# A change to a kernel

A Trainium2 kernel in raw Bass. Each change is traced through the code before it is run; then its result is given, and at the end why.

## The inputs

The reference program's inputs, by name, type and shape:

~~~text
L0_attn_x: float32 [16, 256, 256]
L0_attn_nu_log: float32 [32]
L0_attn_theta_log: float32 [32]
L0_attn_B_re: float32 [32, 256]
L0_attn_B_im: float32 [32, 256]
L0_attn_C_re: float32 [256, 32]
L0_attn_C_im: float32 [256, 32]
L0_attn_D: float32 [256]
L0_ffn_proj1: float32 [1024, 256]
L0_ffn_proj1_bias: float32 [1024]
L0_ffn_proj2: float32 [256, 1024]
L0_ffn_proj2_bias: float32 [256]
L0_ffn_gate_w: float32 [256, 8]
L1_attn_Wq: float32 [256, 3072]
L1_attn_Wkv_a: float32 [256, 128]
L1_attn_kv_norm_w: float32 [64]
L1_attn_Wkv_b: float32 [64, 4096]
L1_attn_Wo: float32 [2048, 256]
L1_ffn_base_w: float32 [256, 256]
L1_ffn_base_b: float32 [256]
L1_ffn_router_w: float32 [8, 256]
L1_ffn_router_b: float32 [8]
L1_ffn_lora_A: float32 [8, 256, 16]
L1_ffn_lora_B: float32 [8, 16, 256]
~~~

## The kernel

This version passes the check below. Parts that the changes do not touch are left out, as marked.

~~~python
from contextlib import ExitStack
import numpy as np
import concourse.bass as bass
from concourse import mybir
F32 = mybir.dt.float32
F32R = mybir.dt.float32r
I32 = mybir.dt.int32
ALU = mybir.AluOpType
ACT = mybir.ActivationFunctionType
AX = mybir.AxisListType
NB = 16
T = 256
D = 256
NH = 16
NT = NB * T // 128
# ... lines 16 to 18 left out
SCALE = 1.0 / float(np.sqrt(192))
BIG = 1e30
OFF_D, OFF_B2, OFF_BB, OFF_RB, OFF_KW, OFF_END = 0, 256, 512, 768, 776, 840
class Program:
# ... lines 23 to 28 left out
    def put(self, engine, name, waits, *instructions):
        step = 16 if engine == "D" else 1
        key = f"{name}_{engine}"
        if key not in self.sems:
            self.sems[key] = self.ctx.enter_context(self.nc.semaphore(key))
            self.count[key] = 0
        self.count[key] += step
        self.queue[engine].append((list(waits), instructions, key, step))
        return key, self.count[key]
    def run(self, engine, e):
        seen = {}
        for waits, instructions, key, step in self.queue[engine]:
            for k, v in waits:
# ... lines 42 to 47 left out
class Ring:
    def __init__(self, buffers):
        self.buffers = buffers
        self.readers = [[] for _ in buffers]
        self.n = 0
    def take(self):
        i = self.n % len(self.buffers)
        self.n += 1
        assert self.readers[i] is not None, "taken again before its readers were named"
        r, self.readers[i] = self.readers[i], None
        return i, self.buffers[i], r
    def free(self, i, *readers):
        self.readers[i] = list(readers)
class Turns:
    def __init__(self, count, first):
        self.count = count
        self.first = first
        self.named = {}
    def readers(self, n):
# ... lines 67 to 73 stand in the diff
        p = Program(nc, ctx)
        put = p.put
        def sb(name, shape, dt=F32, where=ctx):
            return where.enter_context(nc.sbuf_tensor(name, shape, dt))
        X = sb("X", [128, NT, D])
        CONST = sb("CONST", [128, 128 + 256 + 128 + 2])
        ident = CONST[:, 0:128]
# ... lines 81 to 83 left out
        sinT = [CONST[:, 448 + 32 * q:448 + 32 * q + 32] for q in range(2)]
        sgn = CONST[:, 512:513]
        sgnc = CONST[:, 513:514]
# ... lines 87 to 94 stand in the diff
        LB = sb("LB", [128, D])
        l0 = ExitStack()
        stage = [sb(f"stage{i}", [128, 2048], F32, l0) for i in range(3)]
# ... lines 98 to 100 left out
        w2h = sb("w2h", [128, 8, D], F32R, l0)
        w2l = sb("w2l", [128, 8, D], F32R, l0)
# ... lines 103 to 105 left out
        RR = sb("RR", [128, D], F32, l0)
# ... lines 107 to 120 left out
        z0 = sb("z0", [128, 4, D], F32, l0)
        th0 = sb("th0", [128, 2, D], F32, l0)
# ... lines 123 to 127 left out
        ri0 = sb("ri0", [128, 4], I32, l0)
        l0.close()
        l1 = ExitStack()
# ... lines 131 to 140 stand in the diff
        lv = sb("lv", [128, 10, 2], F32, l1)
        st1 = sb("st1", [128, 2, 6], F32, l1)
        mv1 = sb("mv1", [128, 2, 2], F32, l1)
        rs1 = sb("rs1", [128, 5, 2], F32, l1)
# ... lines 145 to 167 stand in the diff
        def load(name, dst, src, waits=()):
            return put("D", name, waits, lambda e: e.dma_start(dst, src))
        d_x = [None] * NC
        def load_x(c):
            d_x[c] = load(f"x{c}", X[:, 4 * c:4 * c + 4, :].rearrange("p a b -> p (a b)"),
                          x[:, 4 * c * D:(4 * c + 4) * D])
        d_nuth = load("nuth", par[:, 0:2], nuth)
        load_x(0)
        d_const = load("const", CONST[:, :], consts)
        d_w1 = load("w1", stage[0][:, :], w1t)
        d_b1 = load("b1", B1[:, :], b1c)
        d_w2 = load("w2", stage[1][:, :], w2t)
# ... lines 180 to 183 left out
        d_wqr = load("wqr", stage[2][:, :], wqr)
        for c in range(2, NC):
            load_x(c)
        def split(waits, src, hi, lo, name):
            a = put("S", name + "h", waits, lambda e: e.activation(hi, src, ACT.Copy))
            b = put("V", name + "l", [*waits, a],
# ... lines 190 to 194 left out
        def rsqrt(waits, v, eps, name, t, ti, eng="V"):
            full, y, a, half = t[:, 0, :], t[:, 4, :], t[:, 1, :], t[:, 3, :]
            put(eng, name, waits, lambda e: e.tensor_scalar(half, v, eps, -0.5, ALU.add, ALU.mult))
# ... lines 198 to 200 left out
            src = ti.bitcast(F32)
            yield
            for n in range(3):
# ... lines 204 to 213 left out
                src = dst
# ... lines 215 to 220 left out
        def ts(dst, src, a, b, o1, o2=ALU.bypass):
# ... lines 222 to 261 left out
        def tables():
# ... lines 263 to 270 left out
            def reduce(c, k, r, w):
                c = vp([c], ts(k, r, 0.15915494309189535, MAGIC, ALU.mult, ALU.add))
                c = vp([c], ts(k, k, MAGIC, None, ALU.subtract))
                for part in (6.28125, 0.0019340515136718750, 1.2556659146932927e-06):
                    c = vp([c], ts(w, k, part, None, ALU.mult))
                    c = vp([c], tt(r, r, w, ALU.subtract))
                return c
            c = yield from ready(reduce(c, turns, col(3), col(25)))
            c = put("V", "par", [c], *[ts(col(32 + i), col(3), float(2 ** i), None, ALU.mult)
                                       for i in range(8)])
            c = yield from ready(reduce(c, col(40, 8), r, col(48, 8)))
            PI = 3.1415925
            ab = col(40, 8)
            c = vp([c], ts(r, r, PI, -PI, ALU.min, ALU.max))
            c = vp([c], ts(ab, r, -1.0, None, ALU.mult))
            c = vp([c], tt(ab, r, ab, ALU.max))
# ... lines 287 to 294 stand in the diff
            c = vp([c], tt(w8, w8, v8, ALU.add))
            c = vp([c], ts(w8, w8, -0.5, 1.5, ALU.mult, ALU.add))
            c = vp([c], tt(s8, s8, w8, ALU.mult))
# ... lines 298 to 300 left out
            yield
            for i in range(8):
                n, ps, pc = 2 ** i, col(48 + i), col(56 + i)
                put("V", "par", [c], lambda e, n=n, ps=ps: e.tensor_scalar(
                    g1[:, 0:n], tsn[:, 0:n], ps, None, ALU.mult))
                a = put("V", "par", [], lambda e, n=n, ps=ps: e.tensor_scalar(
                    g2[:, 0:n], tc[:, 0:n], ps, None, ALU.mult))
                put("V", "par", [a], lambda e, n=n, pc=pc: e.scalar_tensor_tensor(
                    tc[:, n:2 * n], tc[:, 0:n], pc, g1[:, 0:n], ALU.mult, ALU.subtract))
                c = put("V", "par", [], lambda e, n=n, pc=pc: e.scalar_tensor_tensor(
                    tsn[:, n:2 * n], tsn[:, 0:n], pc, g2[:, 0:n], ALU.mult, ALU.add))
# ... lines 312 to 322 left out
        free2 = {i: [] for i in range(3)}
        free_stk = {0: [], 1: []}
        def weights_1(n):
            sl = slice(512 * n, 512 * n + 512)
            k_w1.append(split([d_w1], st3[:, :, sl], w1h[:, :, sl], w1l[:, :, sl], "w1s"))
            free2[0] = list(k_w1[-1])
        def weights_2(n):
            sl = slice(4 * n, 4 * n + 4)
            k_w2.append(split([d_w2], st8[:, sl, :], w2h[:, sl, :], w2l[:, sl, :], "w2s"))
            free2[1] = list(k_w2[-1])
        def weights_b():
            k_b.extend(split([d_bt], stk[:, 0, 0:256].rearrange("p (k n) -> p k n", k=2),
                             bh[:, :, :], bl[:, :, :], "bs"))
            free_stk[0] = list(k_b)
# ... lines 337 to 342 left out
        xt_r = [[], []]
# ... lines 344 to 368 left out
        def three(dst, wh, wl, mh, ml, first, last, skip=False):
            out_ = []
            for j, (a, b) in enumerate(((wl, mh), (wh, ml), (wh, mh))):
                out_.append(lambda e, a=a, b=b, j=j: e.matmul(
                    dst, a, b, start=(first and j == 0), stop=(last and j == 2), skip_group_check=skip))
            return out_
# ... lines 375 to 377 left out
        def l0_scan(c):
            nonlocal g_prev
            q = c % 2
            i, bk, free = ubank.take()
            m = []
            for k in range(2):
                m += three(bk[:, :], bh[:, k, :], bl[:, k, :], xh[q][:, k, :], xl[q][:, k, :], k == 0, k == 1)
            u = put("T", "bu", [*k_b, *k_xt[c], *free], *m)
            ks = []
            for b in range(2):
                r = slice(64 * b, 64 * b + 64)
                s = slice(256 * b, 256 * b + 256)
                ks.append(put("V", "rot", [u, *k_tab, *g_prev], lambda e, r=r, s=s: e.tensor_tensor(
                    g1[r, :], bk[0:64, s], tci[r, :], ALU.mult)))
                ks.append(put("V", "rot", [], lambda e, r=r, s=s: e.tensor_tensor(
                    g2[r, :], bk[64:128, s], tsi[r, :], ALU.mult)))
            ubank.free(i, ks[-1])
            a = put("V", "rot", [ks[-1]], lambda e: e.tensor_tensor(g1[:, :], g1[:, :], g2[:, :], ALU.add))
            a = put("V", "rot", [a], lambda e: e.tensor_tensor_scan(gs[:, :], par[:, 5:6].broadcast_to([128, T]), g1[:, :], 0.0,
                                                                    ALU.mult, ALU.add))
            zs = []
            for b in range(2):
                r = slice(64 * b, 64 * b + 64)
                w = [a, *z_r[b]]
                put("V", "rot", w, lambda e, r=r, b=b: e.tensor_tensor(
                    Z[b][0:64, :], gs[r, :], tc[r, :], ALU.mult))
                zs.append(put("V", "rot", [], lambda e, r=r, b=b: e.tensor_tensor(
# ... lines 405 to 410 stand in the diff
        def l0_y(c, b):
            q = c % 2
            i, bk, free = ybank.take()
            y = put("T", "y", [z_k[c][b], *free], *[
                lambda e, j=j: e.matmul(bk[:, 256 * j:256 * j + 256], Z[b][:, 128 * j:128 * j + 128],
                                        RR[:, :], start=True, stop=True) for j in range(2)])
            z_r[b] = [y]
            db = VEC[:, OFF_D:OFF_D + D].unsqueeze(1).broadcast_to([128, 2, D])
            s0 = xn[q]
            g = put("G", "dx", [k_xn[c], d_vec, *turned[c]], lambda e: e.tensor_tensor(
                s0[:, 2 * b:2 * b + 2, :], s0[:, 2 * b:2 * b + 2, :], db, ALU.mult))
            v = put("V", "sy", [y, g], lambda e: e.tensor_tensor(
                s0[:, 2 * b:2 * b + 2, :], bk[:, :].rearrange("p (a d) -> p a d", a=2),
                s0[:, 2 * b:2 * b + 2, :], ALU.add))
            ybank.free(i, v)
            s_tok[b] = v
            return g
# ... lines 428 to 431 left out
        def l0_up(c, hb):
# ... lines 433 to 435 left out
            sl = slice(128 * hb, 128 * hb + 128)
# ... lines 437 to 450 left out
        def l0_down(c, hb):
# ... lines 452 to 454 left out
            for t in range(4):
                dst = obank[t // 2][:, 256 * (t % 2):256 * (t % 2) + 256]
                sl = slice(128 * t, 128 * t + 128)
# ... lines 458 to 464 left out
        def l0_out(c, t):
# ... lines 466 to 468 left out
            for b in range(2):
                sl = slice(2 * b, 2 * b + 2)
                bb = VEC[:, OFF_B2:OFF_B2 + D].unsqueeze(1).broadcast_to([128, 2, D])
                z = put("V", "z0", [t, d_vec, *z_prev[b]], lambda e, b=b, sl=sl: e.tensor_tensor(
                    z0[:, sl, :], obank[b][:, :].rearrange("p (a d) -> p a d", a=2), bb, ALU.add))
                z_free.append(z)
            for b in range(2):
                sl = slice(2 * b, 2 * b + 2)
                xs = slice(4 * c + 2 * b, 4 * c + 2 * b + 2)
                th = put("S", "th0", [z_free[b], *th_prev], lambda e, sl=sl: e.activation(
                    th0[:, :, :], z0[:, sl, :], ACT.Tanh, scale=0.5))
                a = put("V", "x1", [th], lambda e, sl=sl: e.scalar_tensor_tensor(
                    z0[:, sl, :], th0[:, :, :], 1.0, z0[:, sl, :], ALU.add, ALU.mult))
                th_prev = [a]
                a = put("V", "x1", [a, s_tok[b]], lambda e, sl=sl: e.tensor_tensor(
                    s0[:, sl, :], s0[:, sl, :], z0[:, sl, :], ALU.mult))
                a = put("V", "x1", [a], lambda e, sl=sl, xs=xs: e.scalar_tensor_tensor(
                    X[:, xs, :], s0[:, sl, :], 0.5, X[:, xs, :], ALU.mult, ALU.add))
                z_prev[b] = [a]
            x1_k[c] = a
# ... lines 489 to 502 stand in the diff
            d_wn[g] = [load(f"wn{g}", stage[s][:, :], wqn[:, g * 2048:(g + 1) * 2048], free2[s]),
                       load(f"wk{g}", stk[:, g, :], wkbt[:, g * 512:(g + 1) * 512], free_stk[g])]
        def w_nope(g, k):
            i, bk, free = wbank.take()
            wn = stage[g][:, :].rearrange("p (h d) -> p h d", h=8)
            t = put("T", "wn", [*d_wn[g], *free], *[
# ... lines 509 to 516 stand in the diff
            wbank.free(i, a, b)
            free2[g] = [t]
            free_stk[g] = [t]
            k_w[("n", g, k)] = [a, b]
        d_wo = {}
        def load_o(g):
            d_wo[g] = [load(f"wo{g}", stage[g][:, :], wo[:, g * 2048:(g + 1) * 2048], free2[g]),
                       load(f"wv{g}", stk[:, g, :], wvbt[:, g * 512:(g + 1) * 512], free_stk[g])]
        def w_o(g, i2):
            i, bk, free = wbank.take()
            wv = stage[g][:, :].rearrange("p (h d) -> p h d", h=8)
# ... lines 528 to 558 left out
                    toks.append(put("G", "rt", [d_const], lambda e, q=q, j=j: e.tensor_copy(
                        rope_c[:, q, j, :], cosT[q])))
                    toks.append(put("G", "rt", [], lambda e, q=q, j=j: e.tensor_scalar(
                        rope_s[:, q, j, :], sinT[q], 1.0 if j == 0 else -1.0, 1.0, ALU.mult, ALU.mult)))
            return toks[-1]
        k_rt = rope_tables()
# ... lines 565 to 573 left out
        }
        end0, endw = [], []
        tb = pj = wbank
# ... lines 577 to 590 stand in the diff
        def copy(eng, name, waits, dst, src):
            if eng == "S":
                return put("S", name, waits, lambda e: e.activation(dst, src, ACT.Copy))
            return put("V", name, waits, lambda e: e.tensor_copy(dst, src))
        r_qt, r_z = (Turns(2, lambda n: end0) for _ in range(2))
        r_w = Turns(3, lambda n: end0)
        r_kt, r_yx = (Turns(3, lambda n: endw if n < 2 else end0) for _ in range(2))
        r_kv = Turns(4, lambda n: endw if n < 2 else end0)
# ... lines 599 to 604 stand in the diff
                    *[lambda e, i=i: e.bn_stats(st1[:, i, :], X[:, 2 * b + i, :]) for i in range(2)])
            yield
            a = put("V", "bn1", [a], *[lambda e, i=i: e.bn_aggr(mv1[:, i, :], st1[:, i, :])
                                       for i in range(2)])
            yield
            a = yield from rsqrt([a], mv1[:, :, 1], LN_EPS, "ln1", rs1, ri1[:, :])
            k = put("V", "yn", [a, *r_yn.readers(b)], *[
                lambda e, i=i: e.tensor_scalar(yn[q][:, i, :], X[:, 2 * b + i, :], mv1[:, i, 0:1],
                                               rs1[:, 4, i:i + 1], ALU.subtract, ALU.mult)
                for i in range(2)])
            r_ln.free(b, k)
            B[b] = {"yn": k, "qt": {}}
        def l1_turn(b):
# ... lines 618 to 623 left out
            src = bk[:, :].rearrange("p (k n) -> p k n", k=2)
            hi, lo = yh[b % 3][:, :, :], yl[b % 3][:, :, :]
# ... lines 626 to 633 left out
        def l1_misc(b, t):
            nonlocal bs_free
            q = b % 2
            sl = slice(128 * t, 128 * t + 128)
# ... lines 638 to 643 left out
            c_ = put("S", "mi", [a, *r_mlt.readers(b)], lambda e: e.activation(
                ML[:, t, :], bk[:, 0:264], ACT.Copy))
            pj.free(i, c_)
            m = []
            for k in range(2):
                m += three(bsk[:, 256 * t:256 * t + 256], yh[b % 3][:, k, sl], yl[b % 3][:, k, sl],
# ... lines 650 to 652 left out
            B[b][("mi", t)] = c_
        def vk(c, f, name="kv"):
            return put("V", name, c, f)
        def l1_kv(b):
# ... lines 657 to 667 stand in the diff
            a = vk(w, lambda e: e.tensor_tensor(sq[:, :, :], cl, cl, ALU.mult))
            yield
            a = vk([a], lambda e: e.tensor_reduce(lv[:, 0, :], sq[:, :, :], AX.X, ALU.add))
            a = vk([a], lambda e: e.tensor_scalar(lv[:, 1, :], lv[:, 0, :], 1.0 / 64, None, ALU.mult))
            yield
            a = yield from rsqrt([a], lv[:, 1, :], RMS_EPS, "rms", rs2, ri2[:, :])
            kw = VEC[:, OFF_KW:OFF_KW + 64]
            a = put("V", "kvw", [a, *r_kv.readers(b)], *[
                lambda e, t=t: e.scalar_tensor_tensor(KV[b % 4][:, t, 0:64], ML[:, t, 0:64],
# ... lines 677 to 688 stand in the diff
            B[b]["tk"] = t
        def l1_gate(b):
            w = [B[b][("mi", 0)], B[b][("mi", 1)], *r_mlt.readers(b)]
            L, E1, K1, L2, E2, SG, CT_ = (lg[:, i, :, :] for i in range(7))
            n = "gt"
            def bc(v):
                return v.unsqueeze(2).broadcast_to([128, 2, 8])
            def first_of(c, src, top, hot):
                c = vk(c, lambda e: e.tensor_reduce(top, src, AX.X, ALU.max), n)
                c = vk([c], lambda e: e.tensor_tensor(hot, src, bc(top), ALU.is_equal), n)
                yield
# ... lines 700 to 714 left out
            for _ in range(6):
                yield
            c_ = vk([c_], lambda e: e.tensor_tensor(E1, E1, L2, ALU.mult), n)
            c_ = vk([c_], lambda e: e.tensor_reduce(lv[:, 5, :], E1, AX.X, ALU.add), n)
            yield
            c_ = vk([c_], lambda e: e.reciprocal(lv[:, 6, :], lv[:, 5, :]), n)
            c_ = vk([c_], lambda e: e.scalar_tensor_tensor(E1, E1, 2.0, bc(lv[:, 6, :]), ALU.mult, ALU.mult), n)
            yield
            c_ = vk([c_], lambda e, t=0: e.tensor_tensor(
                ML[:, t, 128:256].rearrange("p (x r) -> p x r", x=8),
                ML[:, t, 128:256].rearrange("p (x r) -> p x r", x=8),
                E1[:, t, :].unsqueeze(2).broadcast_to([128, 8, 16]), ALU.mult), n)
            c_ = vk([c_], lambda e: e.tensor_tensor(
# ... lines 728 to 734 stand in the diff
                lambda e, j=j: e.transpose(bk[:, 128 * j:128 * j + 128], ML[:, j, 128:256], ident)
                for j in range(2)])
            k = put("S", "mt", [t, *r_mt.readers(b)], lambda e: e.activation(
                MT[:, :, :], bk[:, 0:256].rearrange("p (t n) -> p t n", t=2), ACT.Copy))
            tb.free(i, k)
            B[b]["mt"] = k
            r_mlt.free(b, t, *B[b]["kv"])
        def l1_lora(b):
            nonlocal bs_free
            q = b % 2
            m = put("T", "lo", [B[b]["mt"], *k_w["m"]], *[
# ... lines 746 to 749 left out
            bb = VEC[:, OFF_BB:OFF_BB + D].unsqueeze(1).broadcast_to([128, 2, D])
            z = put("V", "z1", [m, *r_z.readers(b)], lambda e: e.tensor_tensor(
                z1[q][:, :, :], bsk[:, :].rearrange("p (t d) -> p t d", t=2), bb, ALU.add))
            bs_free = [z]
            th = put("S", "th1", [z, *r_w.readers(b)], lambda e: e.activation(
                w1b[b % 3][:, :, :], z1[q][:, :, :], ACT.Tanh, scale=0.5))
            def weigh():
                B[b]["w"] = put("V", "w1", [th], lambda e: e.scalar_tensor_tensor(
# ... lines 758 to 807 stand in the diff
            hgrp, two = (pi - 2) // 2, (pi - 2) % 2
            return 1, [[8 * hgrp + 4 * hf + 2 * two + i for i in range(2)] for hf in range(2)]
        def l1_s(b, pi, hf):
            q = b % 2
            qt, heads = pair(pi)
# ... lines 813 to 822 stand in the diff
                r_qt.free(b, s)
            mi, M_, mf = sm.take()
            si, S_, sf = st_ring.take()
            mk = mask1 if qt else mask0
            a = put("V", "s", [s, *mf, *sf], *[
                lambda e, j=j: e.tensor_tensor_reduce(
                    M_[:, nk * j:nk * j + nk], bk[:, nk * j:nk * j + nk], mk, 1.0, 3e38,
                    ALU.add, ALU.min, S_[:, 0, j:j + 1]) for j in range(len(hd))])
            sbk.free(i, a)
            B[b][("s", pi, hf)] = s
            n = len(hd)
            def exps():
                pi_, P_, pf = pp.take()
                x_ = put("S", "p", [a, *pf], *[
                    lambda e, j=j: e.activation(P_[:, nk * j:nk * j + nk], M_[:, nk * j:nk * j + nk],
                                                ACT.Exp, bias=S_[:, 0, j:j + 1], scale=-1.0,
                                                accum_out=S_[:, 1, j:j + 1]) for j in range(n)])
# ... lines 840 to 846 stand in the diff
                    st_ring.free(si, g)
                    B[b][("p", pi, hf)] = (pi_, P_, g)
                later(norms)
            later(exps)
        nev = [0]
        def l1_pt(b, pi, hf):
            qt, heads = pair(pi)
            pi_, P_, g = B[b][("p", pi, hf)]
            i, bk, free = tb.take()
            if qt == 0:
# ... lines 857 to 865 left out
            e_ = copy("V" if nev[0] % 3 == 0 else "S", "pt", [t, *tf], T_[:, :], bk[:, :])
            tb.free(i, e_)
            B[b][("t", pi, hf)] = (ti, T_, e_)
        def l1_pv(b, pi):
            nonlocal ob_free
            q = b % 2
            qt, heads = pair(pi)
# ... lines 873 to 875 left out
            for kb in range(qt + 1):
                for hf in range(2):
                    T_ = tk[hf][1]
                    if qt == 0:
                        dst, src = slice(0, 512), slice(0, 512)
                    else:
                        o = 128 * (heads[hf][0] % 4)
                        dst, src = slice(o, o + 256), slice(256 * kb, 256 * kb + 256)
# ... lines 884 to 889 left out
            if pi < 2 or pi % 2 == 1:
                H = heads[0][0] // 8
                e_ = copy("S" if H else "V", "ot", [m, *r_ot[qt].readers(b)], oT[qt][:, H, :], obk[:, :])
                ob_free = [e_]
                B[b][("o", qt, H)] = e_
            if pi == 5:
                r_kv.free(b, m, B[b]["tk"])
        d_out = []
        def l1_out(b, qt):
            q = b % 2
            i, bk, free = pj.take()
            wk = [t for g in range(2) for i2 in range(2) for t in k_w[("o", g, i2)]]
            m = put("T", "o", [B[b][("o", qt, 0)], B[b][("o", qt, 1)], *wk, *free], *[
                lambda e, c=c: e.matmul(bk[:, 0:256], oT[qt][:, c // 4, 128 * (c % 4):128 * (c % 4) + 128],
# ... lines 904 to 913 stand in the diff
            d = put("D", f"out{qt}", [f], lambda e: e.dma_start(out[:, n * D:(n + 1) * D], fo[qt][:, :]))
            r_fo[qt].free(b, d)
            d_out.append(d)
        waiting = []
        def later(f):
            waiting.append(f)
        def start_step():
            now, waiting[:] = list(waiting), []
            for f in now:
# ... lines 923 to 935 stand in the diff
            start_step()
            for th, per in threads:
                for _ in range(per):
# ... lines 939 to 966 stand in the diff
                    if hb == 7:
                        l0_turn(c + 1, 1)
            if g >= 2:
# ... lines 970 to 972 left out
            if (c, hb) in fill:
                fill[(c, hb)]()
            e = g - 8 * (NC - 1)
# ... lines 976 to 981 stand in the diff
            if e == 3:
                l1_turn(0)
                threads = [(l1_norm(1), 4)]
# ... lines 985 to 988 left out
            if e == 7:
                threads.append((l1_kv(0), 6))
# ... lines 991 to 994 left out
        for th, per in threads:
            drain(th)
        pj, tb = Ring([bank[1], bank[2]]), Ring([bank[0], bank[7]])
# ... lines 998 to 1011 stand in the diff
        l1_misc(1, 0)
# ... lines 1013 to 1022 stand in the diff
            nxt, far = now + 1, now + 2
            start_step()
            if n < total:
                if m == 0 and nxt < NB:
# ... lines 1027 to 1033 stand in the diff
                    next(g, None)
            if n < total:
# ... lines 1036 to 1052 stand in the diff
            if 0 <= n - LAG_V < total and units[n - LAG_V][2] == 1:
                b, pi, hf = units[n - LAG_V]
                l1_pv(b, pi)
            if 0 <= n - LAG_O < total:
                b, pi, hf = units[n - LAG_O]
# ... lines 1058 to 1063 left out
        def _(e):
# ... lines 1065 to 1068 left out
        def _(e):
            p.run("T", e)
        @block.vector
        def _(e):
            p.run("V", e)
        @block.scalar
        def _(e):
            p.run("S", e)
        @block.gpsimd
        def _(e):
            p.run("G", e)
def shape_constants():
    c = np.zeros((128, 514), np.float32)
    c[:, 0:128] = np.eye(128)
    i = np.arange(128)
    c[:, 256:384] = np.where(i[None, :] > i[:, None], BIG, 0.0)
    freqs = (np.float32(1.0) / np.power(np.float32(10000.0), np.arange(0, 64, 2, dtype=np.float32)
                                        / np.float32(64))).astype(np.float32)
    t = (np.arange(T, dtype=np.float32)[:, None] * freqs[None, :]).astype(np.float32)
    for q in range(2):
        a = t[128 * q:128 * q + 128].astype(np.float64)
        c[:, 384 + 32 * q:416 + 32 * q] = np.cos(a)
        c[:, 448 + 32 * q:480 + 32 * q] = np.sin(a)
    quad = i // 32
# ... lines 1093 to 1098 stand in the diff
    a = {k: np.asarray(v) for k, v in inputs.items()}
    def chunks(w):
        k = w.shape[0] // 128
        return w.reshape(k, 128, -1).transpose(1, 0, 2).reshape(128, -1)
    wq = a["L1_attn_Wq"].reshape(D, NH, 192)
    kvb = a["L1_attn_Wkv_b"].reshape(64, NH, 256)
    rope = wq[:, :, 128:]
    wkva = a["L1_attn_Wkv_a"]
    bre, bim = a["L0_attn_B_re"].T, a["L0_attn_B_im"].T
    cre, cim = a["L0_attn_C_re"].T, a["L0_attn_C_im"].T
    vecs = np.concatenate([a["L0_attn_D"], a["L0_ffn_proj2_bias"], a["L1_ffn_base_b"],
                           a["L1_ffn_router_b"], a["L1_attn_kv_norm_w"]])
    nuth = np.stack([a["L0_attn_nu_log"], a["L0_attn_theta_log"]], axis=1)
# ... lines 1112 to 1117 stand in the diff
        "b1c": a["L0_ffn_proj1_bias"].reshape(8, 128).T,
        "bt": chunks(np.concatenate([bre, bim, bim, bre], axis=1)),
        "ct": np.concatenate([cre, cim, cim, cre], axis=0),
        "nuth": np.tile(nuth, (4, 1)),
        "wqn": wq[:, :, :128].transpose(2, 1, 0).reshape(128, -1),
        "wkbt": kvb[:, :, :128].transpose(2, 1, 0).reshape(128, -1),
        "wqr": chunks(np.concatenate([rope[:, :, 0::2], rope[:, :, 1::2]], axis=2).reshape(D, -1)),
        "wkva": chunks(np.concatenate([wkva[:, :64], wkva[:, 64::2], wkva[:, 65::2]], axis=1)
                       ).reshape(128, 2, 128),
        "wvbt": kvb[:, :, 128:].transpose(2, 1, 0).reshape(128, -1),
        "wo": a["L1_attn_Wo"].reshape(NH, 128, D).transpose(1, 0, 2).reshape(128, -1),
# ... lines 1129 to 1135 left out
    for name, v in arrays.items():
        v = np.ascontiguousarray(v)
        feeds[f"in_{name}"] = v
        args.append(nc.dram_tensor(f"in_{name}", v.shape, mybir.dt.from_np(v.dtype),
                                   kind="ExternalInput").ap())
    args.append(nc.dram_tensor("out_0", (128, NT * D), F32, kind="ExternalOutput").ap())
# ... lines 1142 to 1145 left out
~~~

## The check

Each version is built for the chip and then run in the instruction-level simulator with its race detector on. The run must end, and the outputs must be finite and agree with the reference within bounds. A version can fail by a data race, a semaphore race, a deadlock, NaN or inf, wrong values, a read of memory that it has not written, or a refusal by the build. The simulator fills memory that was never written with NaN and refuses most reads of bytes that still belong to an earlier tile.

## Change 1, to the kernel above

~~~diff
--- before.py
+++ after.py
@@ -67,7 +67,7 @@
         return self.first(n) if n < self.count else self.named[n - self.count]
     def free(self, n, *readers):
         self.named[n] = list(readers)
-def build(nc, x, consts, vecs, w1t, w2t, b1c, bt, ct, nuth, wqn, wkbt, wqr, wkva, wvbt, wo,
+def build(nc, x, consts, rows, vecs, w1t, w2t, b1c, bt, ct, nuth, wqn, wkbt, wqr, wkva, wvbt, wo,
           baset, lorab, loraa, routert, out):
     ctx = ExitStack()
     with ctx:
@@ -87,8 +87,8 @@
         VEC = sb("VEC", [128, OFF_END])
         rope_c = sb("rope_c", [128, 2, 2, 32])
         rope_s = sb("rope_s", [128, 2, 2, 32])
-        wq_hi = sb("wq_hi", [128, 2, NH, 128], F32R)
-        wq_lo = sb("wq_lo", [128, 2, NH, 128], F32R)
+        wq_hi = sb("wq_hi", [128, 2, NH // 2, 256], F32R)
+        wq_lo = sb("wq_lo", [128, 2, NH // 2, 256], F32R)
         wm_hi = sb("wm_hi", [128, 2, 520], F32R)
         wm_lo = sb("wm_lo", [128, 2, 520], F32R)
         woe = sb("woe", [128, 8, D])
@@ -131,10 +131,11 @@
         yh = [sb(f"yh{i}", [128, 2, T], F32R, l1) for i in range(2)]
         yl = [sb(f"yl{i}", [128, 2, T], F32R, l1) for i in range(2)]
         yn = [sb(f"yn{i}", [128, 2, D], F32, l1) for i in range(2)]
+        TR = sb("TR", [128, 2, T], F32, l1)
         ML = sb("ML", [128, 2, 264], F32, l1)
         MT = sb("MT", [128, 2, 128], F32, l1)
         KV = [sb(f"KV{i}", [128, 2, 128], F32, l1) for i in range(2)]
-        KT = [sb(f"KT{i}", [128, T], F32, l1) for i in range(2)]
+        KT = [sb(f"KT{i}", [128, 2, T], F32, l1) for i in range(2)]
         kr = sb("kr", [128, 4, 2, 32], F32, l1)
         sq = sb("sq", [128, 2, 64], F32, l1)
         lg = sb("lg", [128, 12, 2, 8], F32, l1)
@@ -145,23 +146,20 @@
         rs2 = sb("rs2", [128, 5, 2], F32, l1)
         ri1 = sb("ri1", [128, 2], I32, l1)
         ri2 = sb("ri2", [128, 2], I32, l1)
-        fo = [sb(f"fo{i}", [128, D], F32, l1) for i in range(2)]
-        pr = [sb(f"pr{i}", [128, D], F32, l1) for i in range(2)]
-        z1 = [sb(f"z1{i}", [128, 2, D], F32, l1) for i in range(1)]
         yh.append(sb("yh2", [128, 2, T], F32R, l1))
         yl.append(sb("yl2", [128, 2, T], F32R, l1))
         KV += [sb(f"KV{i}", [128, 2, 128], F32, l1) for i in range(2, 4)]
-        KT.append(sb("KT2", [128, T], F32, l1))
-        QT = [sb(f"QT{i}", [128, 2, NH, 128], F32, l1) for i in range(2)]
-        QK = [sb(f"QK{i}", [128, 4, 128], F32, l1) for i in range(3)]
-        q1b = [sb(f"q1b{i}", [128, 4, 2, 32], F32, l1) for i in range(3)]
-        q2b = [sb(f"q2b{i}", [128, 4, 2, 32], F32, l1) for i in range(3)]
+        KT.append(sb("KT2", [128, 2, T], F32, l1))
+        QT = [sb(f"QT{i}", [128, NH, T], F32, l1) for i in range(2)]
+        qa = [sb(f"qa{i}", [128, 2, T], F32, l1) for i in range(3)]
+        qs = [sb(f"qs{i}", [128, 2, T], F32, l1) for i in range(3)]
         SM = [sb(f"SM{i}", [128, 512], F32, l1) for i in range(3)]
         PP = [sb(f"PP{i}", [128, 512], F32, l1) for i in range(4)]
         PT = [sb(f"PT{i}", [128, 512], F32, l1) for i in range(4)]
         st_b = [sb(f"stb{i}", [128, 3, 4], F32, l1) for i in range(4)]
         oT = [sb(f"oT{i}", [128, 2, 512], F32, l1) for i in range(2)]
-        z1.append(sb("z11", [128, 2, D], F32, l1))
+        fo = [sb(f"fo{i}", [128, D], F32, l1) for i in range(2)]
+        z1 = [sb(f"z1{i}", [128, 2, D], F32, l1) for i in range(2)]
         w1b = [sb(f"w1b{i}", [128, 2, D], F32, l1) for i in range(3)]
         l1.close()
         bank = [ctx.enter_context(nc.psum_tensor(f"bank{i}", [128, 512], F32)) for i in range(8)]
@@ -287,8 +285,7 @@
             c = vp([c], ts(ab, ab, -1.0, 1.5707963267948966, ALU.mult, ALU.add))
             yield
             c = put("S", "sin", [c], lambda e: e.activation(col(48, 16), col(32, 16), ACT.Sin))
-            for _ in range(3):
-                yield
+            yield "sine"
             s8, c8, w8, v8 = col(48, 8), col(56, 8), col(32, 8), col(40, 8)
             c = vp([c], tt(w8, s8, s8, ALU.mult))
             c = vp([c], tt(v8, c8, c8, ALU.mult))
@@ -405,6 +402,7 @@
                     Z[b][64:128, :], gs[r, :], tsn[r, :], ALU.mult)))
             g_prev = [zs[-1]]
             z_k[c] = zs
+            return u
         z_prev = [[], []]
         th_prev = []
         s_tok = {}
@@ -489,14 +487,17 @@
             xn_r[c % 2] = [a]
         k_w = {}
         def w_rope():
-            src = stage[2][:, :].rearrange("p (k h n) -> p k h n", k=2, h=NH)
-            a = put("S", "wr", [d_wqr], lambda e: e.activation(
-                wq_hi[:, :, :, 64:128], src, ACT.Copy, scale=-SCALE))
-            b = put("V", "wr", [a], lambda e: e.scalar_tensor_tensor(
-                wq_lo[:, :, :, 64:128], src, -SCALE, wq_hi[:, :, :, 64:128].bitcast(F32),
-                ALU.mult, ALU.subtract))
-            free2[2] = [a, b]
-            k_w["r"] = [a, b]
+            src = stage[2][:, :].rearrange("p (k q j n) -> p k q j n", k=2, q=NH // 2, j=2)
+            a, b = [], []
+            for j in range(2):
+                cols = slice(128 + 64 * (1 - j), 192 + 64 * (1 - j))
+                a.append(put("S", "wr", [d_wqr], lambda e, j=j, cols=cols: e.activation(
+                    wq_hi[:, :, :, cols], src[:, :, :, j, :], ACT.Copy, scale=-SCALE)))
+                b.append(put("V", "wr", [a[-1]], lambda e, j=j, cols=cols: e.scalar_tensor_tensor(
+                    wq_lo[:, :, :, cols], src[:, :, :, j, :], -SCALE, wq_hi[:, :, :, cols].bitcast(F32),
+                    ALU.mult, ALU.subtract)))
+            free2[2] = a + b
+            k_w["r"] = a + b
         d_wn = {}
         def load_nope(g):
             s = g
@@ -509,8 +510,8 @@
                 lambda e, j=j: e.matmul(bk[:, 64 * j:64 * j + 64], wn[:, j, 128 * k:128 * k + 128],
                                         stk[:, g, 64 * j:64 * j + 64], start=True, stop=True)
                 for j in range(8)])
-            src = bk[:, :].rearrange("p (h n) -> p h n", h=8)
-            hi, lo = (w[:, k, 8 * g:8 * g + 8, 0:64] for w in (wq_hi, wq_lo))
+            src = bk[:, :].rearrange("p (q n) -> p q n", q=4)
+            hi, lo = (w[:, k, 4 * g:4 * g + 4, 0:128] for w in (wq_hi, wq_lo))
             a = put("S", "wn", [t], lambda e: e.activation(hi, src, ACT.Copy, scale=-SCALE))
             b = put("V", "wn", [t, a], lambda e: e.scalar_tensor_tensor(
                 lo, src, -SCALE, hi.bitcast(F32), ALU.mult, ALU.subtract))
@@ -577,14 +578,14 @@
         sbk = Ring([bank[3], bank[5]])
         obk, bsk = bank[4], bank[6]
         bs_free, ob_free = [], end0
-        qk = Ring(list(zip(QK, q1b, q2b)))
+        qk = Ring(list(zip(qa, qs)))
         sm, pp, pt = Ring(SM), Ring(PP), Ring(PT)
         st_ring = Ring(st_b)
         for r_ in (sbk, qk, sm, pp, pt, st_ring):
             for i in range(len(r_.buffers)):
                 r_.readers[i] = end0
         B = {}
-        k_ramp = []
+        k_ramp, k_tr = [], []
         ramp = lg[:, 11, :, :]
         def flip(n):
             return "S" if n % 2 == 0 else "V"
@@ -599,6 +600,11 @@
         r_yn = Turns(2, lambda n: endw)
         r_mlt, r_mt, r_ln = (Turns(1, lambda n: endw) for _ in range(3))
         r_ot, r_fo = ([Turns(1, lambda n: end0) for _ in range(2)] for _ in range(2))
+        pool_last, pool_half = [], []
+        def pool(name, waits, *fs):
+            t = put("G", name, [*waits, *pool_half], *fs)
+            pool_last[:] = [t]
+            return t
         def l1_norm(b):
             q = b % 2
             a = put("V", "bn1", [x1_k[b // 2], *r_ln.readers(b)],
@@ -657,11 +663,11 @@
             q = b % 2
             w = [B[b][("mi", 0)], B[b][("mi", 1)]]
             r = ML[:, :, 64:128].rearrange("p t (j n) -> p t j n", j=2)
-            g = put("G", "kr", [*w, k_rt, *r_mlt.readers(b)], lambda e: e.tensor_tensor(
+            g = pool("kr", [*w, k_rt, *r_mlt.readers(b)], lambda e: e.tensor_tensor(
                 kr[:, 0:2, :, :], r, rope_c[:, :, :, :], ALU.mult))
-            g = put("G", "kr", [g], lambda e: e.tensor_tensor(
+            g = pool("kr", [g], lambda e: e.tensor_tensor(
                 kr[:, 2:4, :, :], r, rope_s[:, :, :, :], ALU.mult))
-            gg = put("G", "kr", [g, *r_kv.readers(b)], *[
+            gg = pool("kr", [g, *r_kv.readers(b)], *[
                 lambda e, j=j: e.tensor_tensor(KV[b % 4][:, :, 64 + 32 * j:96 + 32 * j], kr[:, 0:2, j, :],
                                                kr[:, 2:4, 1 - j, :], ALU.add) for j in range(2)])
             cl = ML[:, :, 0:64]
@@ -677,12 +683,16 @@
                                                       rs2[:, 4, t:t + 1], kw, ALU.mult, ALU.mult)
                 for t in range(2)])
             yield
+            for _ in range(8):
+                yield
             i, bk, free = tb.take()
             t = put("T", "tk", [a, gg, *free], *[
                 lambda e, j=j: e.transpose(bk[:, 128 * j:128 * j + 128], KV[b % 4][:, j, :], ident)
                 for j in range(2)])
-            k = put("S", "kt", [t, *r_kt.readers(b)], lambda e: e.activation(
-                KT[b % 3][:, :], bk[:, 0:256], ACT.Copy))
+            k = put("S", "kt", [t, *r_kt.readers(b)],
+                    lambda e: e.activation(KT[b % 3][:, 0, :], bk[:, 0:256], ACT.Copy),
+                    lambda e: e.activation(KT[b % 3][0:64, 1, :], bk[64:128, 0:256], ACT.Copy),
+                    lambda e: e.activation(KT[b % 3][64:128, 1, :], bk[0:64, 0:256], ACT.Copy))
             tb.free(i, k)
             B[b]["kt"] = k
             B[b]["kv"] = [a, gg]
@@ -728,7 +738,7 @@
                 ML[:, 1, 128:256].rearrange("p (x r) -> p x r", x=8),
                 ML[:, 1, 128:256].rearrange("p (x r) -> p x r", x=8),
                 E1[:, 1, :].unsqueeze(2).broadcast_to([128, 8, 16]), ALU.mult), n)
-            for _ in range(4):
+            for _ in range(12):
                 yield
             i, bk, free = tb.take()
             t = put("T", "tm", [c_, *free], *[
@@ -758,50 +768,44 @@
                     w1b[b % 3][:, :, :], w1b[b % 3][:, :, :], 1.0, z1[q][:, :, :], ALU.add, ALU.mult))
                 r_z.free(b, B[b]["w"])
             later(weigh)
-        def l1_q(b, t, g):
-            q = b % 2
-            sl = slice(128 * t, 128 * t + 128)
+        def l1_q(b, u):
+            q, g, rot = b % 2, u // 2, u % 2
             i, bk, free = pj.take()
             m = []
-            for k in range(2):
-                m += three(bk[:, :], yh[b % 3][:, k, sl], yl[b % 3][:, k, sl],
-                           wq_hi[:, k, 4 * g:4 * g + 4, :], wq_lo[:, k, 4 * g:4 * g + 4, :],
-                           k == 0, k == 1)
-            wk = [*k_w["r"]]
-            for kk in range(2):
-                wk += k_w[("n", g // 2, kk)]
+            for j in range(2):
+                cols = slice(128 * rot, 128 * rot + 128)
+                for k in range(2):
+                    m += three(bk[:, 256 * j:256 * j + 256], wq_hi[:, k, 2 * g + j, cols],
+                               wq_lo[:, k, 2 * g + j, cols], yh[b % 3][:, k, :], yl[b % 3][:, k, :],
+                               k == 0, k == 1)
+            wk = [*k_w["r"]] if rot else [x for kk in range(2) for x in k_w[("n", g // 2, kk)]]
             a = put("T", "q", [*B[b]["yt"], *wk, *free], *m)
-            if t == 1 and g == 3:
+            if u == 7:
                 r_yx.free(b, a)
-            v = bk[:, :].rearrange("p (h n) -> p h n", h=4)
-            ro = v[:, :, 64:128].rearrange("p h (j n) -> p h j n", j=2)
-            n, (Q, t1, t2), fr = qk.take()
-            c1 = put("S", "q", [a, *fr], lambda e: e.activation(Q[:, :, 0:64], v[:, :, 0:64], ACT.Copy))
-            cb = rope_c[:, t, :, :].rearrange("p j n -> p (j n)").unsqueeze(1).broadcast_to([128, 4, 64])
-            sb2 = rope_s[:, t, :, :].rearrange("p j n -> p (j n)").unsqueeze(1).broadcast_to([128, 4, 64])
-            rf = v[:, :, 64:128]
-            t1f = t1[:, :, :, :].rearrange("p h j n -> p h (j n)")
-            t2f = t2[:, :, :, :].rearrange("p h j n -> p h (j n)")
-            c2 = put("V", "q", [a, k_rt, c1, *fr],
-                     lambda e: e.tensor_tensor(t1f, rf, cb, ALU.mult),
-                     lambda e: e.tensor_tensor(t2f, rf, sb2, ALU.mult))
+            src = bk[:, :].rearrange("p (j t) -> p j t", j=2)
+            even, odd = slice(0, 64), slice(64, 128)
+            if not rot:
+                c = put("S", "qn", [a, *r_qt.readers(b)], *[
+                    lambda e, r=r, o=o: e.activation(QT[q][r, 4 * g + o:4 * g + 4:2, :], src[r, :, :], ACT.Copy)
+                    for o, r in enumerate((even, odd))])
+                pj.free(i, c)
+                B[b]["qt"][g] = [c]
+                return
+            n, (A_, S_), fr = qk.take()
+            c1 = put("S", "qs", [a, *fr], *[
+                lambda e, d=d: e.activation(S_[32 * d:32 * d + 32, :, :], src[32 * (d ^ 1):32 * (d ^ 1) + 32, :, :],
+                                            ACT.Copy) for d in range(4)])
+            cb, sn = (TR[:, x, :].unsqueeze(1).broadcast_to([128, 2, T]) for x in range(2))
+            c2 = put("V", "qa", [c1, *k_tr, *fr], lambda e: e.tensor_tensor(A_[:, :, :], src, cb, ALU.mult))
+            c3 = put("V", "qa", [c1], lambda e: e.tensor_tensor(S_[:, :, :], S_[:, :, :], sn, ALU.mult))
             pj.free(i, c1, c2)
-            c3 = put("G", "q", [c2, *fr], *[
-                lambda e, j=j: e.tensor_tensor(Q[:, :, 64 + 32 * j:96 + 32 * j], t1[:, :, j, :],
-                                               t2[:, :, 1 - j, :], ALU.add) for j in range(2)])
-            B[b][("q", t, g)] = (n, Q, c1, c3)
-        def l1_qt(b, t, g):
-            q = b % 2
-            n, Q, c1, c3 = B[b][("q", t, g)]
-            i, bk, free = tb.take()
-            tr = put("T", "tq", [c1, c3, *free], *[
-                lambda e, j=j: e.transpose(bk[:, 128 * j:128 * j + 128], Q[:, j, :], ident)
-                for j in range(4)])
-            qk.free(n, tr)
-            e_ = copy(flip(g), "qt", [tr, *r_qt.readers(b)],
-                      QT[q][:, t, 4 * g:4 * g + 4, :].rearrange("p h n -> p (h n)"), bk[:, :])
-            tb.free(i, e_)
-            B[b]["qt"][(t, g)] = e_
+            c4 = c3
+            for o, r in enumerate((odd, even)):
+                c4 = pool("q", [c4, *pool_last, *r_qt.readers(b)], lambda e, r=r, o=o: e.tensor_tensor(
+                    QT[q][r, 4 * g + o:4 * g + 4:2, :], A_[r, :, :], S_[r, :, :], ALU.add))
+            pool_half[:] = [c4]
+            qk.free(n, c4)
+            B[b]["qt"][g].append(c4)
         def pair(pi):
             if pi < 2:
                 return 0, [[8 * pi + i for i in range(4)], [8 * pi + 4 + i for i in range(4)]]
@@ -813,10 +817,10 @@
             hd = heads[hf]
             nk = 128 * (qt + 1)
             i, bk, free = sbk.take()
-            w = [B[b]["qt"][(qt, h // 4)] for h in hd]
+            w = B[b]["qt"][hd[0] // 4]
             s = put("T", "s", [B[b]["kt"], *w, *free], *[
-                lambda e, j=j, h=h: e.matmul(bk[:, nk * j:nk * j + nk], QT[q][:, qt, h, :],
-                                             KT[b % 3][:, 0:nk], start=True, stop=True)
+                lambda e, j=j, h=h: e.matmul(bk[:, nk * j:nk * j + nk], QT[q][:, h, 128 * qt:128 * qt + 128],
+                                             KT[b % 3][:, h % 2, 0:nk], start=True, stop=True)
                 for j, h in enumerate(hd)])
             if (pi, hf) == (5, 1):
                 r_kt.free(b, s)
@@ -840,7 +844,7 @@
                 sm.free(mi, x_)
                 def norms():
                     r = put("V", "r", [x_], lambda e: e.reciprocal(S_[:, 2, 0:n], S_[:, 1, 0:n]))
-                    g = put("G", "n", [r], *[
+                    g = pool("n", [r], *[
                         lambda e, j=j: e.tensor_scalar(P_[:, nk * j:nk * j + nk], P_[:, nk * j:nk * j + nk],
                                                        S_[:, 2, j:j + 1], 1.0, ALU.mult, ALU.mult)
                         for j in range(n)])
@@ -904,10 +908,10 @@
                                         woe[:, c, :], start=(c == 0), stop=(c == 7)) for c in range(8)])
             r_ot[qt].free(b, m)
             a = put("V", "o", [m, B[b]["w"], *r_fo[qt].readers(b)], lambda e: e.tensor_tensor(
-                pr[qt][:, :], bk[:, 0:256], w1b[b % 3][:, qt, :], ALU.mult))
+                fo[qt][:, :], bk[:, 0:256], w1b[b % 3][:, qt, :], ALU.mult))
             pj.free(i, a)
             f = put("V", "o", [a], lambda e: e.scalar_tensor_tensor(
-                fo[qt][:, :], pr[qt][:, :], 0.5, X[:, 2 * b + qt, :], ALU.mult, ALU.add))
+                fo[qt][:, :], fo[qt][:, :], 0.5, X[:, 2 * b + qt, :], ALU.mult, ALU.add))
             if qt == 1:
                 r_w.free(b, f)
             n = 2 * b + qt
@@ -923,13 +927,15 @@
                 f()
         make = tables()
         norm = l0_norm(0)
-        for _ in range(20):
+        for _ in range(6):
             next(norm, None)
             next(make, None)
         drain(norm)
+        while next(make) != "sine":
+            pass
         l0_turn(0, 0)
+        weights_1(0)
         l0_turn(0, 1)
-        weights_1(0)
         threads = []
         for g in range(8 * NC + 2):
             c, hb = g // 8, g % 8
@@ -939,28 +945,32 @@
                     next(th, None)
             if g == 1:
                 weights_2(0)
-            if g == 2:
+            if g == 3:
                 weights_1(1)
-            if g == 3:
+            if g == 4:
+                weights_b()
+            if g == 5:
                 weights_2(1)
-                weights_b()
             if g < 8 * NC:
                 last_up = l0_up(c, hb)
+                if g == 8:
+                    l0_y(0, 1)
                 if hb == 0:
                     norm = l0_norm(c + 1) if c + 1 < NC else iter(())
                 for _ in range(3 if hb < 5 else 0):
                     next(norm, None)
-                if c == 0 and hb < 4:
-                    for _ in range(9):
+                if c == 0 and 1 <= hb <= 5:
+                    for _ in range(2):
                         next(make, None)
-                if hb == 4:
+                if hb == (6 if c == 0 else 4):
                     drain(make)
-                    l0_scan(c)
-                if hb == 6:
+                    k_scan = l0_scan(c)
+                if hb == (7 if c == 0 else 6):
                     l0_y(c, 0)
                 if hb == 7:
+                    xt_r[c % 2] = [last_up, k_scan]
+                if hb == 7 and c:
                     l0_y(c, 1)
-                    xt_r[c % 2] = [last_up]
                 if c + 1 < NC:
                     if hb == 6:
                         l0_turn(c + 1, 0)
@@ -976,6 +986,7 @@
             if e == 0:
                 endw += [("wo_T", p.count["wo_T"]), ("wml_V", p.count["wml_V"]),
                          ("wmh_S", p.count["wmh_S"])]
+                k_tr.append(load("tr", TR[:, :, :].rearrange("p a t -> p (a t)"), rows, endw))
                 k_ramp += [put("G", "ra", endw, lambda e, j=j: e.memset(lg[:, 11, :, j:j + 1], 8.0 - j))
                            for j in range(8)]
                 threads = [(l1_norm(0), 6)]
@@ -998,14 +1009,11 @@
         pj.readers = [end0, end0]
         tb.readers = [end0, wbank.readers[0]]
         gate = l1_gate(0)
-        for u in range(9):
+        for u in range(8):
             start_step()
-            if u < 8:
-                l1_q(0, u // 4, u % 4)
+            l1_q(0, u)
             for _ in range(4):
                 next(gate, None)
-            if u >= 1:
-                l1_qt(0, (u - 1) // 4, (u - 1) % 4)
             if u == 7:
                 drain(gate)
         l1_lora(0)
@@ -1013,10 +1021,9 @@
         start_step()
         l1_misc(1, 1)
         threads = [(l1_kv(1), 4)]
-        Q_AT = {0: 0, 1: 1, 2: 2, 3: 3, 4: 4, 7: 5, 8: 6, 9: 7}
-        QT_AT = {1: 0, 2: 1, 3: 2, 4: 3, 5: 4, 8: 5, 9: 6, 10: 7}
+        Q_AT = {0: 0, 1: 1, 2: 2, 3: 3, 4: 4, 5: 5, 6: 6, 7: 7}
         units = [(b, pi, hf) for b in range(NB) for pi in range(6) for hf in range(2)]
-        LAG_T, LAG_V, LAG_O = 3, 5, 7
+        LAG_T, LAG_V, LAG_O = 4, 6, 8
         total = len(units)
         for n in range(total + LAG_O + 1):
             now, m = n // 12, n % 12
@@ -1027,7 +1034,7 @@
                     threads.append((l1_gate(nxt), 6))
                 if m == 1 and far < NB:
                     threads.append((l1_norm(far), 4))
-                if m == 9 and far < NB:
+                if m == 10 and far < NB:
                     threads.append((l1_kv(far), 6))
             for g, per in threads:
                 for _ in range(per):
@@ -1036,17 +1043,15 @@
                 l1_s(*units[n])
                 if nxt < NB:
                     if m in Q_AT:
-                        l1_q(nxt, Q_AT[m] // 4, Q_AT[m] % 4)
-                    if m in QT_AT:
-                        l1_qt(nxt, QT_AT[m] // 4, QT_AT[m] % 4)
-                    if m == 6:
+                        l1_q(nxt, Q_AT[m])
+                    if m == 7:
                         l1_lora(nxt)
                 if far < NB:
                     if m == 6:
                         l1_turn(far)
-                    if m == 7:
+                    if m == 8:
                         l1_misc(far, 0)
-                    if m == 8:
+                    if m == 9:
                         l1_misc(far, 1)
             if 0 <= n - LAG_T < total:
                 l1_pt(*units[n - LAG_T])
@@ -1093,6 +1098,14 @@
     c[:, 512] = np.where(quad % 2 == 0, 1.0, -1.0)
     c[:, 513] = np.where(quad == 0, 1.0, -1.0)
     return c
+def rotation_by_rows():
+    i = np.arange(128)
+    freqs = (np.float32(1.0) / np.power(np.float32(10000.0), np.arange(0, 64, 2, dtype=np.float32)
+                                        / np.float32(64))).astype(np.float32)
+    t = (np.arange(T, dtype=np.float32)[:, None] * freqs[None, :]).astype(np.float32)
+    a = t.astype(np.float64)[:, i % 32].T
+    s = np.where((i // 32) % 2 == 0, -1.0, 1.0)[:, None]
+    return np.concatenate([np.cos(a), s * np.sin(a)], axis=1).astype(np.float32)
 def kernel(**inputs):
     import concourse.bacc as bacc
     from concourse.bass_utils import run_bass_kernel_spmd
@@ -1112,6 +1125,7 @@
     arrays = {
         "x": a["L0_attn_x"].reshape(NT, 128, D).transpose(1, 0, 2).reshape(128, -1),
         "consts": shape_constants(),
+        "rows": rotation_by_rows(),
         "vecs": np.tile(vecs[None, :], (128, 1)),
         "w1t": chunks(a["L0_ffn_proj1"].T),
         "w2t": chunks(a["L0_ffn_proj2"].T),
~~~

### Trace

1. Hunks in order.
- `build` gains `rows`.
- `wq_hi/lo` become [128,2,8,256], with unchanged bytes.
- `TR` is added among the early l1 buffers, and each `KT` doubles.
- `pr` goes, `fo` and `z1` move, and `QK`, `q1b`, `q2b` become `qa`, `qs`. `QT` becomes [128,16,256].
- `tables` yields `"sine"`, and `l0_scan` returns `u`.
- `w_rope` and `w_nope` get pair layouts.
- A `pool` wrapper is added on G. `l1_kv` writes three `KT` pieces, and kv and gate get more yields.
- `l1_q` is rewritten and `l1_qt` removed. `l1_s` has new indices, and `l1_out` works in place in `fo`.
- The layer 0 order, the step tables, the lags and the host arrays change.

2. Do the columns and heads agree? In `w_nope`, matmul j writes bank columns 64j. With `q=4` and n=128, head j is pair j//2, half j%2, so an even head has latent rows 0:64 and an odd head 64:128. In `w_rope`, `cols = 128 + 64*(1-j)`: j=0 gives 192:256, hence rows 64:128 in the rot product, and j=1 gives rows 0:64. `l1_q` u=0 has g=0, rot=0. Rows 0:64 go to heads 0 and 2 (`0:4:2`), rows 64:128 to heads 1 and 3 (`1:4:2`). u=1 writes rows 64:128 of heads 0, 2 and rows 0:64 of heads 1, 3. u=7 has g=3, heads 12 to 15. Every row of all 16 heads is written, and none twice.

3. Does K match? `KT[.,0]` holds latent in 0:64 and rope in 64:128. `KT[.,1]` takes `bk[64:128]` into 0:64 and `bk[0:64]` into 64:128. `l1_s` selects `h % 2`. These agree. The groups read by `hd[0] // 4` are right: pi=0 hf=1 has heads 4..7, and pi=5 hf=1 has 14, 15.

4. Is the rotation sign right? `S_` block d takes block d^1. Even blocks hold the first half, so they need x1·cos − x2·sin. `s = -1` for even blocks gives that, and odd blocks get +sin. K uses `rope_s` −1 for j=1 read through `1 - j`, which is the same formula. The `rows` array is [128,512], matching flat `TR`, and stands after consts in both the dict and the signature.

5. PSUM use in `l1_q`: two accumulation groups share a bank. The second `start` comes after the first group ended. The Trainium skill's PSUM page says `first_mm` clears bits and not data, so group j=0 survives. The operands are 128 columns stationary and 256 moving, at most 512 output columns. S reads the bank in `c1`, and V reads it in `c2`, which waits on `c1`, so no two engines read it at once. `pj.free(i, c1, c2)` covers reuse, since `c3` reads only SBUF.

6. `S_` and `A_` reuse: `c1` waits `*fr`, the previous `c4`. The `c2` wait list has `c1`, `k_tr` and `fr`, and `c3` waits `c1`. The first pool add waits `c3`, which follows `c2` on V's strict FIFO, so it sees both inputs. The second waits the first. G operands start at 64 together or at 0 together, all in SBUF. S partition starts are 0, 32, 64 and 96.

7. Pool cores: the skill's GPSIMD page warns that consecutive Pool instructions do not order the cores. The half-partition adds wait `pool_last`, and later pool calls wait `pool_half`. No core is left to program order around the halves. `kr` still waits `g`.

8. `QT` reuse: `r_qt.readers(b)` names the last score matmul of b−2, and both S and G writers wait on it. The matmul waits both tokens in `B[b]["qt"][g]`. `TR` is loaded once after `endw`, and its only reader waits `k_tr`. In `l1_out`, `a` waits the old DMA and `f` waits `a`, so in-place `fo` holds.

9. Space. Persistent: 32768+2056+3360+1024+32768+8320+8192+1024 = 89512. Early l1: 12288 (yh, yl, yn) + 2048 + 2112 + 1024 + 2048 + 4096 + 1024 + 512 + 768 + 240 = 26160. Rest: 4096+2048+2048+32768+12288+6144+8192+8192+192+8192+2048+4096+6144 = 96448. Total 212120 against about 208 KiB. It fits by about 700 bytes; rounding the small tensors to 32 adds about 230.

10. Do the early buffers overlap live layer 0 data? `stage` is 24576 bytes at the same base. The early set was 22064 and is now 26160, so `kr`'s end, `sq`, `lg`, `st1` and others pass the end of `stage` by up to 1584. The ramp memset waits only on `endw`, while `l0_up` of the last chunk is still coming. If the next l0 tensor is `stk` (two 512-wide slots, 4096 bytes, last read by T under `wo_T`), this is covered, ending at 28672. If it is `w1h`, it is a race. Lines 98 to 100 are left out, so this stays the open point.

11. Layer 0 order. `weights_1(1)` at g=3 precedes hb 4, and `weights_2(1)` at g=5 precedes the down step for hb 4 at g=6. `weights_b` at g=4 precedes the scan at g=6. `l0_y(0,1)` at g=8 comes before the output of chunk 0, which follows the last down step at g=9. `xt_r` now names the scan too, set at hb 7 after g=6. `fill` is unseen; an entry that loads stage before g=5 would suffer, and nothing printed shows one.

12. The sine loop: six steps of `make` must not pass `"sine"`. Two `ready` runs and hidden parts precede it; the printed lines do not count them.

13. Rings after the lags. `pp` slot of unit u is freed at u+4 and retaken at u+5. `pt` of the pair starting at u is freed at u+7 and retaken at u+8. `out(b,1)` comes at block b+1, m=7. `r_w.readers(b+3)` is asked for in block b+2, m=7, later. `r_ot[1]` is freed at 12b+7 before the copy at 12b+13. No assertion fires.

14. Thread budgets. Gate gains 8 yields and one step of six, with `l1_lora` at m=7 giving 48 nexts. Visible gate yields number about 22 plus hidden ones. For b=1, kv runs at 4 a step and must set `B[1]["kv"]` before gate ends. kv has about 15 to 21 yields (5 or 6 steps), gate probably above 24. Close, partly hidden. Misc at m=8, 9 follows lora at m=7 on `bsk`, and kv at m=10 follows both.

15. Every wait names a token already emitted, so no cycle can form. Weighing: layout, signs, waits and rings close. The riskiest new access is the early write past `stage`, closed only if `stk` lies there as the use of `endw` suggests; next come the hidden yield counts. The forecast is a pass, with a race as the leading alternative.

Verdict before the run: it passes the check (chance of passing: 73 in 100).

### Result

The version passed the check.

## Why change 1 passed

A near version failed with a data race:

~~~text
RaceCondition: Serialization hazard (Pool instruction with Q7 core 0 reading SBUF partitions 64-79 then Pool instruction with Q7 core 4 reading SBUF partitions 64-79): the earlier instruction is Pool instruction #113 and engine Pool is only synchronized with Pool instructions through #108 when the current instruction issues; two Q7 cores both reading, or both writing, the same 16 SBUF partitions at the same time can corrupt data and hang the Pool engine (seen on trn2 hardware). Make the Pool engine wait for the earlier instruction's completion before it issues the current one.
Earlier instruction:
[cut]
~~~

From that version to this one (the hunks that bear on the fault; 4 others are left out):

~~~diff
--- before.py
+++ after.py
@@ -601,4 +601,9 @@
         r_mlt, r_mt, r_ln = (Turns(1, lambda n: endw) for _ in range(3))
         r_ot, r_fo = ([Turns(1, lambda n: end0) for _ in range(2)] for _ in range(2))
+        pool_last, pool_half = [], []
+        def pool(name, waits, *fs):
+            t = put("G", name, [*waits, *pool_half], *fs)
+            pool_last[:] = [t]
+            return t
         def l1_norm(b):
             q = b % 2
@@ -659,9 +664,9 @@
             w = [B[b][("mi", 0)], B[b][("mi", 1)]]
             r = ML[:, :, 64:128].rearrange("p t (j n) -> p t j n", j=2)
-            g = put("G", "kr", [*w, k_rt, *r_mlt.readers(b)], lambda e: e.tensor_tensor(
+            g = pool("kr", [*w, k_rt, *r_mlt.readers(b)], lambda e: e.tensor_tensor(
                 kr[:, 0:2, :, :], r, rope_c[:, :, :, :], ALU.mult))
-            g = put("G", "kr", [g], lambda e: e.tensor_tensor(
+            g = pool("kr", [g], lambda e: e.tensor_tensor(
                 kr[:, 2:4, :, :], r, rope_s[:, :, :, :], ALU.mult))
-            gg = put("G", "kr", [g, *r_kv.readers(b)], *[
+            gg = pool("kr", [g, *r_kv.readers(b)], *[
                 lambda e, j=j: e.tensor_tensor(KV[b % 4][:, :, 64 + 32 * j:96 + 32 * j], kr[:, 0:2, j, :],
                                                kr[:, 2:4, 1 - j, :], ALU.add) for j in range(2)])
@@ -793,8 +800,9 @@
             c3 = put("V", "qa", [c1], lambda e: e.tensor_tensor(S_[:, :, :], S_[:, :, :], sn, ALU.mult))
             pj.free(i, c1, c2)
-            c4 = put("G", "q", [c3, *r_qt.readers(b)], *[
-                lambda e, r=r, o=o: e.tensor_tensor(QT[q][r, 4 * g + o:4 * g + 4:2, :], A_[r, :, :],
-                                                    S_[r, :, :], ALU.add)
-                for o, r in enumerate((odd, even))])
+            c4 = c3
+            for o, r in enumerate((odd, even)):
+                c4 = pool("q", [c4, *pool_last, *r_qt.readers(b)], lambda e, r=r, o=o: e.tensor_tensor(
+                    QT[q][r, 4 * g + o:4 * g + 4:2, :], A_[r, :, :], S_[r, :, :], ALU.add))
+            pool_half[:] = [c4]
             qk.free(n, c4)
             B[b]["qt"][g].append(c4)
@@ -837,5 +845,5 @@
                 def norms():
                     r = put("V", "r", [x_], lambda e: e.reciprocal(S_[:, 2, 0:n], S_[:, 1, 0:n]))
-                    g = put("G", "n", [r], *[
+                    g = pool("n", [r], *[
                         lambda e, j=j: e.tensor_scalar(P_[:, nk * j:nk * j + nk], P_[:, nk * j:nk * j + nk],
                                                        S_[:, 2, j:j + 1], 1.0, ALU.mult, ALU.mult)
~~~

The easiest place to break is the Pool work in `l1_q`. The odd add runs on partitions 64:128 (`even, odd = slice(0, 64), slice(64, 128)`), so its core 0 serves partitions 64-79. A full-width Pool instruction starting at 0, such as the `"n"` scaling or `kr`, serves 64-79 with core 4.

The rule comes from the message: two Q7 cores must not both read, or both write, the same 16 partitions at once, and the Pool engine must wait for the earlier instruction. The GPSIMD page adds only that Pool program order does not order the cores.

In the near version `c4` waited for `c3` and `r_qt`, and the later Pool work waited for its own data only. Its message has core 0 and then core 4 reading 64-79, with #113 not awaited. Core 0 on 64-79 needs an operand that starts at 64, and in the printed Pool work only the odd add has one. Core 4 on 64-79 needs one that starts at 0 and reaches past 64, so the second is a full-width instruction; the cut message does not show which.

Now `put("G", name, [*waits, *pool_half], *fs)` holds later Pool work until the halves end, and `*pool_last` holds each half until earlier `pool` work ends. The second half waits for the first through `c4`, so `pool_half[:] = [c4]` covers both. `l1_kv` and `norms` now go through `pool`. The two halves share no partitions, so that one wait does not matter for their own conflict. A run on a chip: not run.

The trace in hindsight. The forecast was right. Step 7 decided it: it names the lines that hold, but argues from program order between cores and misses that cores are counted from the operand's start partition, which is why 64-79 is shared. Step 15 ranks the write past `stage` riskiest, while the near run broke in Pool.

Step 9 adds up: the printed terms sum to 212120, which leaves about 700 bytes before rounding. Step 8 is false in saying that the only reader of `TR` waits `k_tr`: `c2` and `c3` both read it, and `c3` waits only `c1`. It is covered because it stands behind `c2` in V's in-order queue.

The result settles space, the `stage` overlap, the sine count and the thread budgets for this build and simulator. Steps 10, 12 and 14 rested on left-out lines or estimates.

To carry over. When a Pool instruction is put on a partition range that does not start where its neighbours' ranges start, map the cores from each start partition and check for a completion wait in both directions wherever different cores read, or write, the same 16 partitions.
